# A change to a kernel

A Trainium2 kernel in raw Bass for eight cores. Each change is traced through the code before it is run; then its result is given, and at the end why.

## The inputs

From the reference program:

~~~python
kernel_name = 'mk_prb_d1_jaxref_1024_b3e958'
def setup_inputs(seed: int = 0):
    np.random.seed(seed)
    _w = jnp.asarray
    def _L0_attn_setup():
        import jax, jax.numpy as jnp
        import numpy as np
        EMBED_DIM = 1024
        NUM_HEADS = 16
        HEAD_DIM = EMBED_DIM // NUM_HEADS
        key = jax.random.key(seed)
        k1, k2, k3 = jax.random.split(key, 3)
        B, S, E = (2, 2048, EMBED_DIM)
        x = jax.random.normal(k1, (B, S, E), dtype=jnp.float32)
        w_qkv = jax.random.normal(k2, (3 * E, E), dtype=jnp.float32) * (1.0 / np.sqrt(E))
        w_out = jax.random.normal(k3, (E, E), dtype=jnp.float32) * (1.0 / np.sqrt(E))
        return {'x': x, 'w_qkv': w_qkv, 'w_out': w_out}
    _L0_attn_in = _L0_attn_setup()
    def _L0_ffn_setup():
        import jax, jax.numpy as jnp
        import numpy as np
        B, S, D, H, E, K = (4, 2048, 1024, 4096, 4, 2)
        key = jax.random.key(seed)
        ks = jax.random.split(key, 7)
        s1 = 1.0 / np.sqrt(D)
        s2 = 1.0 / np.sqrt(H)
        return {'x': jax.random.normal(ks[0], (B, S, D), jnp.float32), 'w1': jax.random.uniform(ks[1], (E, D, H), jnp.float32, -s1, s1), 'b1': jax.random.uniform(ks[2], (E, H), jnp.float32, -s1, s1), 'w2': jax.random.uniform(ks[3], (E, H, D), jnp.float32, -s2, s2), 'b2': jax.random.uniform(ks[4], (E, D), jnp.float32, -s2, s2), 'wr': jax.random.uniform(ks[5], (D, E), jnp.float32, -s1, s1), 'br': jax.random.uniform(ks[6], (E,), jnp.float32, -s1, s1)}
    _L0_ffn_in = _L0_ffn_setup()
    _d = {
        "L0_attn_x": _L0_attn_in["x"],
        "L0_attn_w_qkv": _L0_attn_in["w_qkv"],
        "L0_attn_w_out": _L0_attn_in["w_out"],
        "L0_ffn_w1": _L0_ffn_in["w1"],
        "L0_ffn_b1": _L0_ffn_in["b1"],
        "L0_ffn_w2": _L0_ffn_in["w2"],
        "L0_ffn_b2": _L0_ffn_in["b2"],
        "L0_ffn_wr": _L0_ffn_in["wr"],
        "L0_ffn_br": _L0_ffn_in["br"],
    }
    _x0 = _d["L0_attn_x"]
    _d["L0_attn_x"] = jax.random.normal(jax.random.fold_in(jax.random.key(seed), 1), (8, 2048, 1024), dtype=_x0.dtype)
    del _x0
    return _d
~~~

## The kernel

This version passes the check below. Parts that the changes do not touch are left out, as marked.

~~~python
import contextlib
import numpy as np
import concourse.bass as bass
import concourse.mybir as mybir
from concourse.bass_utils import run_bass_kernel_spmd
F32 = mybir.dt.float32
BF16 = mybir.dt.bfloat16
I32 = mybir.dt.int32
AF = mybir.ActivationFunctionType
ALU = mybir.AluOpType
AX = mybir.AxisListType
S = 2048
D = 1024
NE = 4
HID = 4096
NTS = 16
NDC = 8
NPAIR = 8
CAP = 1088
NT = 8
XS = 1152
NQT = 8
STEPS = [(hp, qt, s) for hp in range(NPAIR) for qt in range(NQT) for s in range(qt + 1)]
N_ST = len(STEPS)
PER_PAIR = N_ST // NPAIR
def is_last(i):
    return STEPS[i][2] == STEPS[i][1]
def is_first(i):
    return STEPS[i][2] == 0
def blocks_of(i):
    hp, qt, s = STEPS[i]
    return (2 * s, 256), (2 * s + 1, 128 if s == qt else 256)
def step_cost(i):
    return 0.9 if is_last(i) else 1.0
LAST_N = np.cumsum([is_last(i) for i in range(N_ST)]).tolist()
LOG_PIECES = [(ts, k) for ts in range(NTS) for k in range(NE)]
ROUTE = ("logits", "max", "cmp", "mask", "gate", "gate2", "gate3")
LATE = ("cum", "slot", "slot2", "high", "low", "scr", "B0", "B1", "B2", "B3", "B4",
        "A0a", "A0b", "A1a", "A1b", "A2a", "A2b", "A3a", "A3b")
N_LOG = 3 * len(LOG_PIECES) - 2
STEP_LATE = N_LOG + 11
NP = 6
P_MOVE = (198, 252)
I_GATHER = 234
def tile_groups():
    order = []
    for ts in range(NTS):
        order.append(("v", 0, ts))
        if ts % 4 == 3:
            order += [("k", 0, ts // 4), ("q", 0, ts // 4)]
    n_front = len(order)
    size = {"k": 8, "q": 8, "v": 8, "o": 8, "rank": 1, "list": 16, "x": 4}
    due, free = {}, {}
    for hp in range(1, NPAIR):
        for tt in range(4):
            due[("k", hp, tt)] = PER_PAIR * hp + tt * (2 * tt + 1) + 2 * tt
            due[("q", hp, tt)] = PER_PAIR * hp + tt * (2 * tt + 1)
            free[("k", hp, tt)] = free[("q", hp, tt)] = PER_PAIR * (hp - 1) - 2
    for ts in range(NTS):
        n = ts // 2
        due[("v", 1, ts)] = 4 * PER_PAIR + n * (n + 1) // 2 + n + 4
        free[("v", 1, ts)] = 0
    todo = sorted(due, key=lambda g: (due[g], g[0], g[2]))
    total = 8 * len(todo) + 72
    all_ = sum(step_cost(k) for k in range(N_ST))
    done, at, soon, now = {}, [None, 0], [], [0]
    n_qk, n_a, n_b, n_c = [[0] * (N_ST // 2 + 1) for _ in range(4)]
    def pull(n):
        got, end = 0, False
        while n > 0 and not end:
            if at[0] is None:
                ready = [x for x in todo if free[x] <= now[0]]
                if soon and not (ready and due[ready[0]] <= now[0] + 9):
                    g = soon.pop(0)
                else:
                    if not ready:
                        break
                    g = ready[0]
                    todo.remove(g)
                at[0], at[1] = g, 0
                order.append(g)
            at[1] += 1
            n, got = n - 1, got + 1
            if at[1] == size[at[0][0]]:
                done[at[0]] = now[0]
                at[0] = None
                end = True
        return got, end
    def need(step):
        late = [g for g in todo if due[g] <= step]
        left = size[at[0][0]] - at[1] if at[0] else 0
        return 8 * len(late) + left if late or at[0] and due.get(at[0], 999) <= step else 0
    pops, cum, n_list = 0, 0.0, 0
    for j in range(N_ST // 2 + 1):
        i = 2 * j
        now[0] = i
        while need(i + 3):
            got, _ = pull(1)
            n_qk[j] += got
            pops += got
        cum += sum(step_cost(k) for k in (i, i + 1) if k < N_ST)
        if i == N_LOG + 6:
            soon.append(("rank",))
            pops -= 1
        if i >= STEP_LATE + len(LATE) and n_list < NE:
            soon.append(("list", n_list))
            n_list += 1
            pops -= 16
        for b in range(3):
            if i == I_GATHER + 8 * b + 10:
                soon += [("x", t, half) for t in range(3 * b, 3 * b + 3) for half in range(2)]
                pops -= 24
        for k in (i - 8, i - 7):
            if k >= 7 * PER_PAIR and is_last(k) and STEPS[k][1] % 2 == 1:
                q = STEPS[k][1] // 2
                for ts in range(4 * q, 4 * q + 4):
                    for half in range(2):
                        todo.append(("o", ts, half))
                        due[todo[-1]], free[todo[-1]] = 999, 0
        want = max(0, int(round(total * min(1.0, cum / all_))) - pops, need(i + 7))
        if i >= 2 and is_first(i - 2) and not is_last(i - 2):
            n_a[j], _ = pull(want)
        elif i >= 2 and is_last(i - 2) or soon and soon[0][0] == "x" and at[0] is None:
            n_b[j], _ = pull(want)
        n_c[j], _ = pull(max(want - n_a[j] - n_b[j], 4 if soon and soon[0][0] == "x" else 0))
        pops += n_a[j] + n_b[j] + n_c[j]
    n_loop = len(order)
    todo += [("o", ts, half) for ts in range(NTS) for half in range(2)
             if ("o", ts, half) not in done and ("o", ts, half) not in todo and ("o", ts, half) != at[0]]
    for g in todo:
        free[g] = 0
    while todo or at[0]:
        pull(1)
    return order, size, n_front, n_loop, n_qk, n_a, n_b, n_c, done
ORDER, SIZE, N_FRONT, N_LOOP, N_QK, N_A, N_B, N_C, DONE_AT = tile_groups()
PLACE = {g: n for n, g in enumerate(ORDER)}
def kq_done(hp):
    gs = [(x, hp, tt) for x in "kq" for tt in range(4)]
    return max(DONE_AT.get(g, -2) for g in gs) + 2, max(PLACE[g] for g in gs)
BANK = {g: (0, 1, 5, 6)[n % 4] if n < N_FRONT else 0 if n < N_LOOP else (2, 3, 4, 0)[(n - N_LOOP) % 4]
        for n, g in enumerate(ORDER)}
def on_act(g):
    return g[0] == "v" and g[1] == 0 or g[0] == "o" and g[2] == 1 and PLACE[g] >= N_LOOP
def before_in_bank(n):
    same = [p for p in range(n) if BANK[ORDER[p]] == BANK[ORDER[n]]]
    return same[-1] if same else -1
EV_ACT = np.cumsum([on_act(g) for g in ORDER]).tolist()
EV_DVE = np.cumsum([not on_act(g) for g in ORDER]).tolist()
def finished(start, n):
    out, pos = [], 0
    for g in ORDER[N_FRONT:]:
        pos += SIZE[g[0]]
        if start < pos <= start + n:
            out.append(g)
    return out, start + n
def rows_done(j):
    start = sum(N_QK[:j]) + sum(N_A[:j]) + sum(N_B[:j]) + sum(N_C[:j])
    out, _ = finished(start, N_QK[j] + N_A[j] + N_B[j] + N_C[j])
    return [g[1] for g in out if g[0] == "o" and g[2] == 1]
def build_nc():
    nc = bass.Bass("TRN2", target_bir_lowering=False)
    x_h = nc.dram_tensor("x", [S, D], F32, kind="ExternalInput")
    wqk_h = nc.dram_tensor("wqk", [NPAIR, 128, 2048], F32, kind="ExternalInput")
    wv_h = nc.dram_tensor("wv", [2, 128, 4096], F32, kind="ExternalInput")
    wo_h = nc.dram_tensor("wo", [128, 8192], F32, kind="ExternalInput")
    w1_h = nc.dram_tensor("w1", [NE, D, HID], F32, kind="ExternalInput")
    b1_h = nc.dram_tensor("b1t", [128, 128], F32, kind="ExternalInput")
    w2_h = nc.dram_tensor("w2", [NE, HID, D], F32, kind="ExternalInput")
    b2_h = nc.dram_tensor("b2", [NE, D], F32, kind="ExternalInput")
    wr_h = nc.dram_tensor("wrt", [NE, D], F32, kind="ExternalInput")
    br_h = nc.dram_tensor("br", [NE], F32, kind="ExternalInput")
    y_h = nc.dram_tensor("y", [S, D], F32, kind="ExternalOutput")
    xn_h = nc.dram_tensor("xn_tm", [S, D], BF16, kind="Internal")
    crow_h = nc.dram_tensor("crow", [NE, D], F32, kind="Internal")
    y2 = y_h.ap().rearrange("n (h d) -> (n h) d", h=2)
    base = (nc.sbuf_base + 31) // 32 * 32
    def at(name, shape, dt, off):
        return nc.alloc_sbuf_tensor_at(name, shape, dt, offset=base + off)
    top = [0]
    def small(name, shape, dt=F32):
        size = 2 if dt == BF16 else 4
        for s in shape[1:]:
            size *= s
        t = at(name, shape, dt, top[0])
        top[0] += (size + 31) // 32 * 32
        return t
# ... lines 187 to 227 left out
    high = small("high", [128, 64])
    low = small("low", [128, 64])
# ... lines 230 to 241 left out
    SMALL = 10304
# ... lines 243 to 245 left out
    o_g = o_v + 49152
    o_qk = o_g + 8192
# ... lines 248 to 269 left out
    i128 = at("i128", [128, 128], I32, o_xg + 16384)
    amat = [at(f"amat{e}", [128, 2048], BF16, o_wv + 4096 * e) for e in range(NE)]
    bmat = at("bmat", [128, 5120], BF16, o_xg)
    scr = at("scr", [128, 1024], F32, o_xg + 10240)
    lst = at("lst", [128, 320], F32, o_xg + 14336)
    NXT = 12
    xt = [at(f"xt{t}", [128, 1024], F32, o) for t, o in
          enumerate([o_cat + 4096 * t for t in range(8)] + [o_p + 4096 * t for t in range(4)])]
    xnb = [at(f"xnb{i}", [128, 1024], BF16, (o_g if i < 4 else o_qk) + 2048 * i) for i in range(8)]
    xl = [at(f"xl{i}", [128, 1024], F32, o) for i, o in
          enumerate((o_g, o_g + 4096, o_cat + 24576, o_cat + 28672))]
    xr = [at(f"xr{i}", [128, 1024], F32, o) for i, o in enumerate((o_wp, o_wp + 4096, o_g, o_g + 4096))]
    w1b = [at(f"w1b{i}", [128, 4096], BF16, o_xn + 8192 * i) for i in range(4)]
    h_sb = at("h_sb", [128, 16 * CAP], BF16, o_v)
    b2bc = at("b2bc", [128, 1024], F32, o_v + 34816)
    cbc = at("cbc", [128, 1024], F32, o_v + 34816 + 4096)
    cful = at("cful", [128, 1024], F32, o_v + 34816 + 8192)
    yh = at("yh", [128, 512], F32, o_v + 34816 + 12288)
    cp = at("cp", [128, 512], F32, o_p + 16384)
    w2b = [at(f"w2b{i}", [128, 4096], BF16, o_qk + 8192 * i) for i in range(4)]
    yacc = at("yacc", [128, NT * 1024], F32, o_cat)
    xg = [at("xg0", [128, 8 * XS], BF16, o_xg), at("xg1", [128, 8 * XS], BF16, o_wv)]
    xstA = [at(f"xstA{i}", [128, 1024], BF16, o_g + 2048 * i) for i in range(3)]
    NB = 7
    xstB = [at(f"xstB{i}", [128, 1024], BF16, o_wv + 18432 + 2048 * i if i < 3 else o_g + 2048 * (i - 3))
            for i in range(NB)]
    assert o_xg + 18432 <= nc.sbuf_top - base, (o_xg + 18432, nc.sbuf_top - base)
    SC = [nc.alloc_psum_tensor(f"SC{i}", [128, 1024], F32) for i in range(3)]
    PC = nc.alloc_psum_tensor("PC", [128, 512], F32)
    PF = nc.alloc_psum_tensor("PF", [128, 512], F32)
    ACC = PC
    FB = [PF[:], PC[:], SC[0][:, 0:512], SC[0][:, 512:1024], SC[1][:, 0:512],
          SC[2][:, 0:512], SC[2][:, 512:1024]]
    PH = [SC[2][:, 0:512], SC[2][:, 512:1024], PC[:], PF[:]]
    PY = [SC[0][:], SC[1][:]]
    ctx = contextlib.ExitStack()
    def sem(name):
        return ctx.enter_context(nc.semaphore(name))
    s_con, s_b1, s_br, s_wr = sem("consts"), sem("b1"), sem("br"), sem("wr")
    s_x, s_xl = [sem(f"x{t}") for t in range(NXT)], [sem(f"xl{b}") for b in range(4)]
    s_wva, s_wv, s_wq, s_wo = sem("wv0a"), [sem("wv0"), sem("wv1")], [sem("wq0"), sem("wq1")], sem("wo")
    s_mv, s_r = sem("mean_var"), sem("rstd")
    s_xnb, s_xs, s_tin = sem("xnb_made"), [sem(f"xn_stored{b}") for b in range(8)], sem("xn_transposed")
    s_tea = sem("xn_evicted")
    s_g, s_gev, s_gea = sem("group_done"), sem("group_evicted_dve"), sem("group_evicted_act")
    s_lx = sem("logits_of_tile")
    s_qk, s_exp, s_msk, s_av = sem("scores"), sem("exp"), sem("masked"), sem("values")
    s_nb, s_ln, s_rcp, s_cat = sem("acc_copied"), sem("log_sum"), sem("inv_sum"), sem("cat_made")
    s_dif, s_ex, s_msk2, s_lists = sem("gate_dif"), sem("gate_exp"), sem("mask2_made"), sem("list_operands")
    s_idx, s_hp, s_hps, s_hidx = sem("idx_made"), sem("half_made"), sem("half_shifted"), sem("half_idx_made")
    s_xy, s_y0 = sem("x_in_y"), [sem(f"y0_{b}") for b in range(4)]
    s_ga, s_xz = [sem(f"gathA{t}") for t in range(3)], sem("xg_zeroed")
    s_gb, s_tr, s_xe = [sem(f"gathB{t}") for t in range(NB)], sem("rows_transposed"), sem("rows_evicted")
    s_w1, s_w2 = [sem(f"w1_{b}") for b in range(4)], [sem(f"w2_{b}") for b in range(4)]
    s_b2, s_cp, s_crow, s_cbc = sem("b2_row"), sem("cp_made"), sem("crow_stored"), sem("cbc_read")
    s_cful, s_yhf, s_yf = sem("cful_made"), sem("yh_final"), sem("y_final")
    s_h, s_gelu, s_py, s_pye = sem("h_done"), sem("gelu"), sem("py_done"), sem("py_evicted")
    s_sc, s_sch, s_scc = sem("scat"), sem("scat_half"), sem("scat_const")
    mv3 = mv[:].rearrange("p (t c) -> p t c", c=2)
    def v_pair(half, ts):
        return bass.AP(v_sb, ts * 1536 + half * 768, [[NTS * 1536, 128], [192, 4], [128, 2], [1, 64]])
    def p_of(i):
        if i % NP < 4:
            return p_fix[i % NP]
        return p_mov[sum(i >= m for m in P_MOVE)][i % NP - 4]
    class Stage:
        def __init__(self, slot0, chunks, half):
            self.slot0, self.chunks, self.half = slot0, chunks, half
            self.n = len(chunks)
            self.at = [sum(chunks[:k]) for k in range(self.n)]
            self.py = {}
            for step in range(8):
                for t in (["h"] if half else []) + list(range(NT)):
                    self.py[(step, t)] = len(self.py)
        def tile_q(self, e_, t):
            return e_ * 16 + self.slot0 // 128 + t
    main = Stage(0, (364, 364, 360), True)
    rest = Stage(1024, (512, 512), False)
    MAIN_PY = len(main.py)
# ... lines 349 to 351 left out
    def rows_before(first, e_):
        return 9 * (e_ - 1) if first else 27 + 8 * e_
    def turned(f, e_, u, hc):
        t = {1: 0, 2: 1, 3: 2, 4: 3, 5: 4, 6: 5, 7: 6, 12: 7, 13: 8}.get(hc, 9) if u else 9
        return t if e_ < NE - 1 and t < (9 if f else 8) else None
    def sp_b2(s, e_):
        s.dma_start(b2bc[:], bass.AP(b2_h, e_ * D, [[0, 128], [1, D]])).then_inc(s_b2, 16)
    def sp_crow(s, e_):
        s.wait_ge(s_cp, e_ + 1)
        for k in range(2):
            s.dma_start(bass.AP(crow_h, e_ * D + k * 512, [[512, 1], [1, 512]]),
                        cp[64 * k + 63:64 * k + 64, :]).then_inc(s_crow, 16)
        s.wait_ge(s_crow, 32 * (e_ + 1))
        s.dma_start(cbc[:], bass.AP(crow_h, e_ * D, [[0, 128], [1, D]])).then_inc(s_cbc, 16)
    def sp_ffn(s, st):
        f = st.half
        for e_ in range(NE):
            if f:
                sp_crow(s, e_)
                if e_ < NE - 1:
                    s.wait_ge(s_cful, e_ + 1)
                    sp_b2(s, e_ + 1)
            else:
                if e_ > 0:
                    s.wait_ge(s_pye, PY0[f] + st.py[(2 * e_ - 1, NT - 1)] + 1)
                s.dma_start(cbc[:], bass.AP(crow_h, e_ * D, [[0, 128], [1, D]])).then_inc(s_cbc, 16)
    def sp_prog(s):
        for ts in range(NTS):
# ... lines 380 to 389 left out
        for b in range(8):
            s.wait_ge(s_xs[b], 32)
        for ts in range(NTS):
            if ts >= 4:
                s.wait_ge(s_lx, ts - 3)
            s.dma_start(xl[ts % 4][:], x_h.ap()[ts * 128:(ts + 1) * 128, :]).then_inc(s_xl[ts % 4], 16)
        for ts in range(NTS):
            s.wait_ge(s_av, N_LOG + 2 * ts)
            s.dma_start(y_h.ap()[ts * 128:(ts + 1) * 128, :], x_h.ap()[ts * 128:(ts + 1) * 128, :]).then_inc(s_xy, 16)
        s.wait_ge(s_hp, 1)
# ... lines 400 to 407 left out
    def pool_wqk(g, hp):
        g.dma_start(wp[hp % 2][:], wqk_h.ap()[hp]).then_inc(s_wq[hp % 2], 16)
    def pool_wv(g, i):
        g.dma_start(wv[i][:], wv_h.ap()[i]).then_inc(s_wv[i], 16)
    def pool_w1(g, step, b):
        e_, u = divmod(step, 2)
        g.dma_start(w1b[b][:].rearrange("p (dc hh) -> p dc hh", hh=512),
                    w1_h.ap()[e_, :, u * 2048 + b * 512:u * 2048 + (b + 1) * 512]
                    .rearrange("(dc p) hh -> p dc hh", p=128)).then_inc(s_w1[b], 16)
    def pool_w2(g, step, b):
        e_, u = divmod(step, 2)
        r0 = u * 2048 + b * 512
        g.dma_start(w2b[b][:].rearrange("p (hc d2) -> p hc d2", d2=1024),
                    w2_h.ap()[e_, r0:r0 + 512, :].rearrange("(hc p) d2 -> p hc d2", p=128)).then_inc(s_w2[b], 16)
    def pool_gather(g, q, buf, sem_):
        g.indirect_dma_start(buf[:], None, xn_h.ap(), bass.IndirectOffsetOnAxis(idx_sb[:, q:q + 1], 0)
                             ).then_inc(sem_, 16)
    def pool_expert_rows(g, st, e_, ts):
        for t in ts:
            m = rows_before(st.half, e_) + t
            if m >= NB:
                g.wait_ge(s_tr, m - NB + 1)
            pool_gather(g, st.tile_q(e_, t), xstB[m % NB], s_gb[m % NB])
    def pool_scatter(g, q, src, sem_):
        g.indirect_dma_start(y_h.ap(), bass.IndirectOffsetOnAxis(idx_sb[:, q:q + 1], 0), src, None,
                             compute_op=ALU.add).then_inc(sem_, 16)
    def pool_const(g, e_, t):
        q = e_ * 16 + 8 + t
        if t == 0:
            g.indirect_dma_start(y_h.ap(), bass.IndirectOffsetOnAxis(uidx[:, q:q + 1], 0), cful[0:64, :],
                                 None, compute_op=ALU.add).then_inc(s_scc, 16)
        else:
            pool_scatter(g, q, cful[:], s_scc)
# ... lines 441 to 486 left out
    def pool_cat(g, m):
        hp, q = divmod(m, 4)
        g.wait_ge(s_rcp, m + 1)
        o = hp * S + q * 512
        g.tensor_tensor(cat[0:64, o:o + 512], nb[m % 2][0:64, 0:512], rcp[0:64, :], ALU.mult)
        g.tensor_tensor(cat[64:128, o:o + 512], nb[m % 2][64:128, 512:1024], rcp[64:128, :], ALU.mult).then_inc(s_cat)
        g.wait_ge(s_cat, m + 1)
    def pool_add_y(g, ts):
        for half in range(2):
            gr = ("o", ts, half)
            g.wait_ge(s_gea if on_act(gr) else s_gev, (EV_ACT if on_act(gr) else EV_DVE)[PLACE[gr]])
        g.dma_start(y_h.ap()[ts * 128:(ts + 1) * 128, :], xr[ts % 4][:], accum_op=ALU.add
                    ).then_inc(s_y0[ts % 4], 16)
    def pool_prog(g):
# ... lines 501 to 537 left out
                        pattern=[[1, 4], [-1, 4]], channel_multiplier=0)
        g.affine_select(out=tri_bf[:], in_=tri_bf[:], compare_op=ALU.is_ge, fill=0.0,
                        base=0, pattern=[[1, 128]], channel_multiplier=-1).then_inc(s_con)
        for ts in range(NTS):
            if ts == 12:
                pool_wqk(g, 1)
                pool_wv(g, 1)
            g.wait_ge(s_xnb, ts + 1)
            g.dma_start(xn_h.ap()[ts * 128:(ts + 1) * 128, :], xnb[ts % 8][:]).then_inc(s_xs[ts % 8], 16)
        rows = 0
        for i in range(N_ST):
            for k in (i - 7, i - 8):
                if 0 <= k and is_last(k) and STEPS[k][1] % 2 == 1 and k + (8 if STEPS[k][1] == 1 else 7) == i:
                    pool_cat(g, LAST_N[k] // 2 - 1)
            for hp in range(NPAIR - 2):
                if i == kq_done(hp)[0]:
                    g.wait_ge(s_g, kq_done(hp)[1] + 1)
                    pool_wqk(g, hp + 2)
            if i == I_GATHER:
                g.wait_ge(s_idx, 1)
                g.dma_start(wo[:], wo_h.ap()).then_inc(s_wo, 16)
            if i >= I_GATHER and (i - I_GATHER) % 8 == 0 and rows < 9:
                if rows:
                    g.wait_ge(s_g, PLACE[("x", rows - 1, 1)] + 1)
                for t in range(rows, rows + 3):
                    pool_gather(g, t, xstA[t % 3], s_ga[t % 3])
                rows += 3
                for k in range(3):
                    g.wait_ge(s_ga[k], 16 * (rows // 3))
            if i == kq_done(7)[0]:
                g.wait_ge(s_g, kq_done(7)[1] + 1)
                for b in range(4):
                    pool_w1(g, 0, b)
                g.wait_ge(s_xy, 16 * NTS)
            if i % 2 == 0 and i > kq_done(7)[0]:
                for ts in rows_done(i // 2 - 1):
                    pool_add_y(g, ts)
        for j in (N_ST // 2 - 1, N_ST // 2):
            for ts in rows_done(j):
                pool_add_y(g, ts)
        pool_cat(g, 31)
        added = [ts for j in range(N_ST // 2 + 1) for ts in rows_done(j)]
        for ts in range(len(added), NTS):
            if ts == max(12, len(added)):
                g.wait_ge(s_cat, 32)
                for b in range(4):
                    pool_w2(g, 0, b)
            pool_add_y(g, ts)
        g.wait_ge(s_hidx, 1)
        pool_ffn(g, main)
        with g.If(g.value_load(nmxi[0:1, 0:1]) > CAP - 1):
            pool_ffn(g, rest)
    cursor = [0, 0]
    def pe_group_mm(t, n):
        while n > 0:
            place, dc = cursor
            gr = ORDER[place]
            kind, b = gr[0], BANK[gr]
            if dc == 0:
                prev = before_in_bank(place)
                if prev >= 0:
                    t.wait_ge(s_gea if on_act(ORDER[prev]) else s_gev,
                              (EV_ACT if on_act(ORDER[prev]) else EV_DVE)[prev])
                if kind in "kq":
                    hp, tt = gr[1:]
                    t.wait_ge(s_wq[hp % 2], 16 * (hp // 2 + 1))
                    t.wait_ge(s_tea, 4 * tt + 4)
                if kind == "v":
                    half, ts = gr[1:]
                    t.wait_ge(s_wv[half] if half else s_wva, 16)
                    t.wait_ge(s_tea, ts + 1)
                if kind == "o":
                    t.wait_ge(s_wo, 16)
                    t.wait_ge(s_cat, 28 + gr[1] // 4 + 1)
                if kind == "x":
                    t.wait_ge(s_ga[gr[1] % 3], 16 * (gr[1] // 3 + 1))
                if kind == "rank":
                    t.wait_ge(s_msk2, 1)
                if kind == "list":
                    t.wait_ge(s_lists, gr[1] + 1)
            if kind == "rank":
                t.matmul(FB[0][:, 0:64], tri[:], mask2[:], start=True, stop=True)
                t.matmul(FB[0][:, 64:128], onesq[:], mask2[:], start=True, stop=True).then_inc(s_g)
            elif kind == "x":
                ch = gr[2] * 4 + dc
                m = t.matmul(FB[b][:, dc * 128:(dc + 1) * 128], xstA[gr[1] % 3][:, ch * 128:(ch + 1) * 128],
                             identb[:], start=True, stop=True)
                if dc == 3:
                    m.then_inc(s_g)
            elif kind == "list":
                e_, ts = gr[1], dc
                m = t.matmul(FB[b][:, 0:80], amat[e_][:, ts * 128:(ts + 1) * 128],
                             bmat[:, (ts * 4 + e_) * 80:(ts * 4 + e_ + 1) * 80], start=(ts == 0), stop=(ts == NTS - 1))
                if ts == NTS - 1:
                    m.then_inc(s_g)
            else:
                if kind == "v":
                    half, ts = gr[1:]
                    if (half, ts, dc) == (0, 0, 4):
                        t.wait_ge(s_wv[0], 16)
                    lhs = xn_fm[:, dc * S + ts * 128:dc * S + (ts + 1) * 128]
                    rhs = wv[half][:, dc * 512:(dc + 1) * 512]
                elif kind == "o":
                    ts, half = gr[1:]
                    lhs = cat[:, dc * S + ts * 128:dc * S + (ts + 1) * 128]
                    rhs = wo[:, dc * 1024 + half * 512:dc * 1024 + (half + 1) * 512]
                else:
                    hp, tt = gr[1:]
# ... lines 646 to 649 left out
                if dc == NDC - 1:
                    m.then_inc(s_g)
            cursor[1] += 1
            if cursor[1] == SIZE[kind]:
                cursor[0], cursor[1] = place + 1, 0
            n -= 1
    def pe_xn(t, ts):
        tb = SC[ts % 2]
        t.wait_ge(s_xnb, ts + 1)
        if ts >= 2:
            t.wait_ge(s_tea, ts - 1)
        for dc in range(NDC):
            m = t.matmul(tb[:, dc * 128:(dc + 1) * 128], xnb[ts % 8][:, dc * 128:(dc + 1) * 128],
                         identb[:], start=True, stop=True)
        m.then_inc(s_tin)
    def pe_scores(t, i):
# ... lines 666 to 670 left out
        else:
            for b in (5, 6):
                prev = max(p for p in range(N_FRONT) if BANK[ORDER[p]] == b)
                t.wait_ge(s_gea if on_act(ORDER[prev]) else s_gev,
                          (EV_ACT if on_act(ORDER[prev]) else EV_DVE)[prev])
        if is_first(i) or s % 2 == 0:
            t.wait_ge(s_gev, max(EV_DVE[PLACE[("k", hp, (2 * s + 1) // 4)]], EV_DVE[PLACE[("q", hp, qt // 2)]]))
        for u, (kb, n) in enumerate(blocks_of(i)):
            for h in range(2):
                m = t.matmul(SC[i % 3][:, h * 512 + u * 256:h * 512 + u * 256 + n],
                             k_sb[hp % 2][h * 64:h * 64 + 64, kb * 128:(kb + 1) * 128],
                             q_sb[hp % 2][h * 64:h * 64 + 64, (qt + 1) * 256 - n:(qt + 1) * 256],
                             start=True, stop=True)
        m.then_inc(s_qk)
    def pe_values(t, i):
        hp, qt, s = STEPS[i]
# ... lines 687 to 691 left out
        if on_act(g):
            t.wait_ge(s_gea, EV_ACT[PLACE[g]])
        else:
            t.wait_ge(s_gev, EV_DVE[PLACE[g]])
        if i == 0:
            prev = max(p for p in range(N_FRONT) if BANK[ORDER[p]] == 1)
            t.wait_ge(s_gea if on_act(ORDER[prev]) else s_gev,
                      (EV_ACT if on_act(ORDER[prev]) else EV_DVE)[prev])
        elif is_first(i):
# ... lines 701 to 719 left out
        for dc in range(NDC):
# ... lines 721 to 723 left out
    def pe_ffn(t, st):
# ... lines 725 to 728 left out
        for step in range(8):
            e_, u = divmod(step, 2)
            if u == 0 and f:
                t.wait_ge(s_xz, e_ + 1)
            elif u == 0:
                t.wait_ge(s_xe, rows_before(f, e_) + 8)
            for hc in range(16):
# ... lines 736 to 741 left out
                for k in range(n):
# ... lines 743 to 747 left out
                    elif i == 3:
                        last = max(p for p in range(len(ORDER)) if BANK[ORDER[p]] == 0)
                        t.wait_ge(s_gea if on_act(ORDER[last]) else s_gev,
                                  (EV_ACT if on_act(ORDER[last]) else EV_DVE)[last])
                    elif i == 2:
# ... lines 753 to 791 left out
        for ts in range(NTS):
# ... lines 793 to 820 left out
    def act_v_out(a, ts):
        gr = ("v", 0, ts)
        a.wait_ge(s_g, PLACE[gr] + 1)
        a.activation(v_pair(0, ts), FB[BANK[gr]].rearrange("p (a h c) -> p a h c", h=2, c=64),
                     AF.Identity).then_inc(s_gea)
    def act_o_out(a, gr):
        ts = gr[1]
        a.wait_ge(s_g, PLACE[gr] + 1)
        if ts >= 4:
            a.wait_ge(s_y0[ts % 4], 16 * (ts // 4))
        a.activation(xr[ts % 4][:, 512:1024], FB[BANK[gr]], AF.Identity).then_inc(s_gea)
    def act_xn_out(a, ts):
        a.wait_ge(s_tin, ts + 1)
        a.activation(bass.AP(xn_fm, ts * 128, [[NDC * S, 128], [S, NDC], [1, 128]]),
                     SC[ts % 2][:, 0:1024].rearrange("p (c t) -> p c t", t=128), AF.Identity).then_inc(s_tea)
    def act_rstd(a, ts):
        a.wait_ge(s_mv, ts + 1)
        a.activation(std_a[:, ts:ts + 1], mv3[:, ts:ts + 1, 1], AF.Ln, bias=ceps[:, 0:1])
        a.drain()
        a.activation(r_a[:, ts:ts + 1], std_a[:, ts:ts + 1], AF.Exp, scale=-0.5).then_inc(s_r)
    def act_exp(a, i):
        a.wait_ge(s_qk, i + 1)
        if i >= NP:
            a.wait_ge(s_av, i - NP + 1)
        if i == P_MOVE[0] + 4:
            a.wait_ge(s_lx, NTS)
        n = 384 if is_last(i) else 512
        a.activation(p_of(i)[:].rearrange("p (h c) -> p h c", h=2)[:, :, 0:n],
                     SC[i % 3][:].rearrange("p (h c) -> p h c", h=2)[:, :, 0:n],
                     AF.Exp, bias=cneg8[:, 0:1], scale=0.125).then_inc(s_exp)
    def act_log(a, m, h):
        b = nb[m % 2]
        if h == 0:
            a.wait_ge(s_nb, 2 * m + 2)
            if m >= 1:
                a.wait_ge(s_cat, m)
            a.activation(rcp[0:64, :], b[64:128, 0:512], AF.Ln)
        else:
            a.activation(rcp[64:128, :], b[0:64, 512:1024], AF.Ln).then_inc(s_ln)
    def act_inverse(a, m):
        a.wait_ge(s_ln, m + 1)
        a.activation(rcp[:], rcp[:], AF.Exp, scale=-1.0).then_inc(s_rcp)
    def act_sums(a, i):
        for d in range(4, 8):
            k = i - d
            if 0 <= k < N_ST and is_last(k) and STEPS[k][1] % 2 == 1:
                m = LAST_N[k] // 2 - 1
                at_ = {1: (5, 6, 7), 7: (4, 4, 5)}.get(STEPS[k][1], (4, 5, 6))
                if d == at_[0]:
                    act_log(a, m, 0)
                if d == at_[1]:
                    act_log(a, m, 1)
                if d == at_[2]:
                    act_inverse(a, m)
# ... lines 875 to 887 left out
    def act_prog(a):
# ... lines 889 to 891 left out
                act_rstd(a, m)
            if 1 <= m < NTS + 1:
                act_xn_out(a, m - 1)
            if m >= 3:
                act_v_out(a, m - 3)
        act_exp(a, 0)
        for i in range(N_ST):
            if i + 1 < N_ST:
                act_exp(a, i + 1)
            if i == N_LOG + 2:
                a.wait_ge(s_dif, 1)
                a.activation(exa[:], g2a[:], AF.Exp).then_inc(s_ex)
            act_sums(a, i)
        for i in range(N_ST, N_ST + 7):
            act_sums(a, i)
        for gr in ORDER[N_LOOP:]:
            if on_act(gr):
                act_o_out(a, gr)
        a.wait_ge(s_b1, 16)
# ... lines 911 to 918 left out
    cmpb4 = cmpb[:].rearrange("p (t e j) -> p t e j", e=4, j=4)
    def dve_logit(v, ts, k):
        v.drain()
        if k == 0:
            v.wait_ge(s_xl[ts % 4], 16 * (ts // 4 + 1))
        m = v.scalar_tensor_tensor(junk[:], xl[ts % 4][:], mv[:, 2 * ts:2 * ts + 1], wr_bc[:, k * 1024:(k + 1) * 1024],
                                   ALU.subtract, ALU.mult, accum_out=lraw[:, ts * 4 + k:ts * 4 + k + 1])
        if k == NE - 1:
            m.then_inc(s_lx)
    def dve_route(v, what):
# ... lines 929 to 977 left out
        if what == "slot":
            v.tensor_copy(nef[:], cumA[:, 60:64])
            v.tensor_tensor(cumB[:], cumA[:], totf[:], ALU.subtract)
            v.drain()
            v.tensor_reduce(nmxf[:], nef[:], AX.X, ALU.max)
            v.tensor_tensor(spf[:], spf[:], cumB[:], ALU.add)
            v.drain()
            v.tensor_copy(nmxi[:], nmxf[:])
        if what == "slot2":
            v.tensor_tensor(unf[:].rearrange("p (ts k) -> p ts k", k=4), bass.AP(tid_f, 0, [[16, 128], [1, 16], [0, 4]]),
                            bass.AP(nef, 0, [[4, 128], [0, 16], [1, 4]]), ALU.add)
# ... lines 989 to 991 left out
            v.tensor_tensor(spf[:], spf[:], unf[:], ALU.subtract)
            v.drain()
            v.tensor_tensor(spf[:], spf[:], mask2[:], ALU.mult)
            v.drain()
            v.tensor_tensor(posf[:], spf[:], unf[:], ALU.add)
        scr3 = scr[:].rearrange("p (q k) -> p q k", k=16)
        if what == "high":
            v.tensor_tensor(scr3, bass.AP(posf, 0, [[64, 128], [1, 64], [0, 16]]),
                            bass.AP(thr16, 0, [[16, 128], [0, 64], [1, 16]]), ALU.is_ge)
            v.drain()
            v.tensor_reduce(high[:], scr3, AX.X, ALU.add)
        if what == "low":
            v.scalar_tensor_tensor(low[:], high[:], -128.0, posf[:], ALU.mult, ALU.add)
        if what == "scr":
            v.tensor_tensor(scr3, bass.AP(high, 0, [[64, 128], [1, 64], [0, 16]]),
                            bass.AP(iota16, 0, [[16, 128], [0, 64], [1, 16]]), ALU.is_equal)
        b3 = bmat[:].rearrange("p (q c k) -> p q c k", c=5, k=16)
        if what == "B0":
            v.tensor_scalar_mul(b3[:, :, 0, :], scr3, tid_f[:, 0:1])
        if what == "B1":
            v.tensor_tensor(bass.AP(bmat, 16, [[5120, 128], [320, 16], [80, 4], [1, 16]]),
                            scr[:].rearrange("p (t e k) -> p t e k", e=4, k=16),
                            bass.AP(iota16, 0, [[16, 128], [1, 16], [0, 4], [0, 16]]), ALU.mult)
        if what in ("B2", "B3", "B4"):
            c = int(what[1]) - 2
            g = (g1, g2, g3)[c]
            v.tensor_tensor(b3[:, :, 2 + c, :], scr3, bass.AP(g, 0, [[64, 128], [1, 64], [0, 16]]), ALU.mult)
        if what[0] == "A":
            e_, t0 = int(what[1]), 8 * (what[2] == "b")
            if what == "A0a":
                v.wait_ge(s_av, P_MOVE[0])
            m = v.tensor_tensor(amat[e_][:, t0 * 128:(t0 + 8) * 128].rearrange("p (t j) -> p t j", j=128),
                                bass.AP(low, e_ + 4 * t0, [[64, 128], [4, 8], [0, 128]]),
# ... lines 1025 to 1041 left out
    def dve_half_lists(v):
        g3d = gate_sb[:].rearrange("p (e k) -> p e k", e=NE)
        v.tensor_scalar(not63[:], last63[:], -1.0, 1.0, ALU.mult, ALU.add)
        v.wait_ge(s_hps, 32)
        v.drain()
        v.tensor_scalar(hidx[:], hpf[:, 0:4], 2.0, upper[:, 0:1], ALU.mult, ALU.add).then_inc(s_hidx)
        v.tensor_scalar(hgate[:], hpf[:, 4:8], last63[:, 0:1], not63[:, 0:1], ALU.mult, ALU.add)
        v.tensor_scalar(g3d[:, :, 8], g3d[:, :, 8], from63[:, 0:1], None, ALU.mult)
        v.drain()
        v.tensor_scalar(homg[:], hgate[:], -1.0, 1.0, ALU.mult, ALU.add)
    def dve_group_out(v, gr):
        if on_act(gr):
            return
        v.wait_ge(s_g, PLACE[gr] + 1)
        bank = FB[BANK[gr]]
        if gr[0] in "kq":
            hp, tt = gr[1:]
            dst = (q_sb if gr[0] == "q" else k_sb)[hp % 2]
            v.tensor_copy(dst[:, tt * 512:(tt + 1) * 512], bank).then_inc(s_gev)
        elif gr[0] == "v":
            half, ts = gr[1:]
            v.tensor_copy(v_pair(half, ts), bank.rearrange("p (a h c) -> p a h c", h=2, c=64)).then_inc(s_gev)
        elif gr[0] == "o":
            ts, half = gr[1:]
            if ts >= 4:
                v.wait_ge(s_y0[ts % 4], 16 * (ts // 4))
            v.tensor_copy(xr[ts % 4][:, half * 512:(half + 1) * 512], bank).then_inc(s_gev)
# ... lines 1069 to 1071 left out
        elif gr[0] == "rank":
            v.tensor_copy(spf[:], FB[0][:, 0:64])
            v.tensor_copy(totf[:], FB[0][:, 64:128]).then_inc(s_gev)
        else:
            v.tensor_copy(lst[:, gr[1] * 80:(gr[1] + 1) * 80], bank[:, 0:80]).then_inc(s_gev)
            if PLACE[gr] == max(PLACE[("list", e_)] for e_ in range(NE)):
                dve_lists(v)
    def dve_mask(v, i):
        v.wait_ge(s_exp, i + 1)
        d = p_of(i)[:].rearrange("p (b c) -> p b c", b=4)[:, :, 0:128]
        v.tensor_tensor(d, d, bass.AP(tri_bf, 0, [[128, 128], [0, 4], [1, 128]]), ALU.mult).then_inc(s_msk)
    def dve_acc(v, i):
        n = LAST_N[i] - 1
        m, half = divmod(n, 2)
        if m >= 2:
            v.wait_ge(s_cat, m - 1)
        v.wait_ge(s_av, i + 1)
        v.tensor_copy(bass.AP(nb[m % 2], half * 256, [[1024, 128], [512, 2], [1, 256]]),
                      ACC[:].rearrange("p (h c) -> p h c", h=2)).then_inc(s_nb)
# ... lines 1091 to 1113 left out
    def dve_const(v, e_):
        v.wait_ge(s_cbc, 16 * (e_ + 1))
        v.wait_ge(s_scc, 16 * 8 * e_)
        v.tensor_tensor(cful[:], cbc[:], b2bc[:], ALU.add).then_inc(s_cful)
        for k in range(2):
            m = v.scalar_tensor_tensor(yh[64 * k:64 * k + 64, :], cbc[64 * k:64 * k + 64, 512 * k:512 * k + 512],
                                       homg[64 * k:64 * k + 64, e_:e_ + 1], yh[64 * k:64 * k + 64, :],
                                       ALU.mult, ALU.add)
        m.then_inc(s_yhf)
# ... lines 1123 to 1164 left out
    def dve_zero(v, e_):
        v.drain()
        v.memset(bass.AP(xg[e_ % 2], CAP - 1, [[8 * XS, 128], [XS, 8], [1, 1]]), 0.0).then_inc(s_xz)
    def dve_turned(v, f, e_, tile):
        m = rows_before(f, e_) + tile
        v.wait_ge(s_tr, m + 1)
        v.tensor_copy(bass.AP(xg[e_ % 2], tile * 128, [[8 * XS, 128], [XS, 8], [1, 128]]),
                      PY[m % 2].rearrange("p (c t) -> p c t", t=128)).then_inc(s_xe)
    def dve_item(v, i):
        if i % 3 == 0 and i // 3 < len(LOG_PIECES):
            dve_logit(v, *LOG_PIECES[i // 3])
        if N_LOG <= i < N_LOG + len(ROUTE):
            dve_route(v, ROUTE[i - N_LOG])
        if STEP_LATE <= i < STEP_LATE + len(LATE):
            dve_route(v, LATE[i - STEP_LATE])
    def dve_prog(v):
        front = ORDER[:N_FRONT]
        for m in range(NTS + 1):
            if m < NTS:
                v.wait_ge(s_x[m % NXT], 16 * (m // NXT + 1))
                for h in range(2):
                    v.bn_stats(bst[:, (m % 4) * 12 + h * 6:(m % 4) * 12 + h * 6 + 6],
                               xt[m % NXT][:, h * 512:(h + 1) * 512])
                v.drain()
                v.bn_aggr(mv[:, 2 * m:2 * m + 2],
                          bst[:, (m % 4) * 12:(m % 4) * 12 + 12].rearrange("p (h c) -> p h c", c=6)).then_inc(s_mv)
            if m >= 1:
                ts = m - 1
                v.wait_ge(s_r, ts + 1)
                if ts >= 8:
                    v.wait_ge(s_tin, ts - 7)
                    v.wait_ge(s_xs[ts % 8], 16)
                v.tensor_scalar(xnb[ts % 8][:], xt[ts % NXT][:], mv[:, 2 * ts:2 * ts + 1], r_a[:, ts:ts + 1],
                                ALU.subtract, ALU.mult).then_inc(s_xnb)
# ... lines 1199 to 1213 left out
        for j in range(N_ST // 2 + 1):
            i = 2 * j
            out, pos = finished(pos, N_QK[j] + N_A[j])
            for gr in out:
                dve_group_out(v, gr)
            if j and is_last(i - 2):
                dve_acc(v, i - 2)
            if i < N_ST and is_last(i):
                dve_mask(v, i)
            out, pos = finished(pos, N_B[j])
            for gr in out:
                dve_group_out(v, gr)
            if j and is_last(i - 1):
                dve_acc(v, i - 1)
            out, pos = finished(pos, N_C[j])
            for gr in out:
                dve_group_out(v, gr)
            if i < N_ST and is_last(i + 1):
                dve_mask(v, i + 1)
            if i < N_ST:
                dve_item(v, i)
                dve_item(v, i + 1)
            if i == I_GATHER + 16:
                dve_half_lists(v)
        dve_zero(v, 0)
        out, pos = finished(pos, 10 ** 6)
        for gr in out:
            dve_group_out(v, gr)
        dve_ffn(v, main)
        v.drain()
        with v.If(v.value_load(nmxi[0:1, 0:1]) > CAP - 1):
            v.tensor_scalar(omg[:], gate_sb[:], -1.0, None, ALU.mult)
            v.drain()
            dve_ffn(v, rest)
    with nc.Block() as blk:
# ... lines 1249 to 1252 left out
        blk.scalar(act_prog)
    return nc, ctx
_CACHE = {}
def kernel(L0_attn_x, L0_attn_w_qkv, L0_attn_w_out, L0_ffn_w1, L0_ffn_b1,
# ... lines 1257 to 1282 left out
~~~

## The check

Each version is built for the chip and then run in the instruction-level simulator with its race detector on. The run must end, and the outputs must be finite and agree with the reference within bounds. A version can fail by a data race, a semaphore race, a deadlock, NaN or inf, wrong values, a read of memory that it has not written, or a refusal by the build. The simulator fills memory that was never written with NaN and refuses most reads of bytes that still belong to an earlier tile.

## Change 1, to the kernel above

~~~diff
--- before.py
+++ after.py
@@ -35,13 +35,18 @@
 LAST_N = np.cumsum([is_last(i) for i in range(N_ST)]).tolist()
 LOG_PIECES = [(ts, k) for ts in range(NTS) for k in range(NE)]
 ROUTE = ("logits", "max", "cmp", "mask", "gate", "gate2", "gate3")
-LATE = ("cum", "slot", "slot2", "high", "low", "scr", "B0", "B1", "B2", "B3", "B4",
+LATE = ("cum", "slot", "slot2", "high", "high2", "scr", "B0", "B1", "B2", "B3", "B4",
         "A0a", "A0b", "A1a", "A1b", "A2a", "A2b", "A3a", "A3b")
-N_LOG = 3 * len(LOG_PIECES) - 2
-STEP_LATE = N_LOG + 11
+LOG0 = 6
+def log_piece(i):
+    n, at = divmod(i - LOG0, 5)
+    return 2 * n + at // 2 if i >= LOG0 and at in (0, 2) and 2 * n + at // 2 < len(LOG_PIECES) else None
+N_LOG = LOG0 + 5 * len(LOG_PIECES) // 2 - 2
+STEP_LATE = N_LOG + 2 * len(ROUTE)
 NP = 6
-P_MOVE = (198, 252)
-I_GATHER = 234
+P_MOVE = (174, 252)
+I_GATHER = (230, 254)
+X_TILES = (range(0, 4), range(4, 9))
 def tile_groups():
     order = []
     for ts in range(NTS):
@@ -61,7 +66,7 @@
         due[("v", 1, ts)] = 4 * PER_PAIR + n * (n + 1) // 2 + n + 4
         free[("v", 1, ts)] = 0
     todo = sorted(due, key=lambda g: (due[g], g[0], g[2]))
-    total = 8 * len(todo) + 72
+    total = 8 * len(todo) + 64
     all_ = sum(step_cost(k) for k in range(N_ST))
     done, at, soon, now = {}, [None, 0], [], [0]
     n_qk, n_a, n_b, n_c = [[0] * (N_ST // 2 + 1) for _ in range(4)]
@@ -69,8 +74,8 @@
         got, end = 0, False
         while n > 0 and not end:
             if at[0] is None:
-                ready = [x for x in todo if free[x] <= now[0]]
-                if soon and not (ready and due[ready[0]] <= now[0] + 9):
+                ready = [x for x in todo if free[x] <= now[0] and (now[0] >= 8 or x[0] == "v")]
+                if soon and (soon[0][0] != "x" or not ready or due[ready[0]] > now[0] + 9):
                     g = soon.pop(0)
                 else:
                     if not ready:
@@ -99,19 +104,19 @@
             n_qk[j] += got
             pops += got
         cum += sum(step_cost(k) for k in (i, i + 1) if k < N_ST)
-        if i == N_LOG + 6:
+        if i == N_LOG + 10:
             soon.append(("rank",))
             pops -= 1
-        if i >= STEP_LATE + len(LATE) and n_list < NE:
+        if i >= STEP_LATE + 2 * len(LATE) and n_list < NE:
             soon.append(("list", n_list))
             n_list += 1
             pops -= 16
-        for b in range(3):
-            if i == I_GATHER + 8 * b + 10:
-                soon += [("x", t, half) for t in range(3 * b, 3 * b + 3) for half in range(2)]
-                pops -= 24
+        for b in range(2):
+            if i == I_GATHER[b] + 10:
+                soon += [("x", t, half) for t in X_TILES[b] for half in range(2)]
+                pops -= 8 * len(X_TILES[b])
         for k in (i - 8, i - 7):
-            if k >= 7 * PER_PAIR and is_last(k) and STEPS[k][1] % 2 == 1:
+            if k >= 7 * PER_PAIR and is_last(k) and STEPS[k][1] == 1:
                 q = STEPS[k][1] // 2
                 for ts in range(4 * q, 4 * q + 4):
                     for half in range(2):
@@ -289,7 +294,8 @@
     w2b = [at(f"w2b{i}", [128, 4096], BF16, o_qk + 8192 * i) for i in range(4)]
     yacc = at("yacc", [128, NT * 1024], F32, o_cat)
     xg = [at("xg0", [128, 8 * XS], BF16, o_xg), at("xg1", [128, 8 * XS], BF16, o_wv)]
-    xstA = [at(f"xstA{i}", [128, 1024], BF16, o_g + 2048 * i) for i in range(3)]
+    xstA = [at(f"xstA{i}", [128, 1024], BF16, o) for i, o in
+            enumerate([o_g, o_g + 2048, o_g + 4096, o_g + 6144, o_qk + 4096, o_qk + 6144])]
     NB = 7
     xstB = [at(f"xstB{i}", [128, 1024], BF16, o_wv + 18432 + 2048 * i if i < 3 else o_g + 2048 * (i - 3))
             for i in range(NB)]
@@ -318,7 +324,7 @@
     s_dif, s_ex, s_msk2, s_lists = sem("gate_dif"), sem("gate_exp"), sem("mask2_made"), sem("list_operands")
     s_idx, s_hp, s_hps, s_hidx = sem("idx_made"), sem("half_made"), sem("half_shifted"), sem("half_idx_made")
     s_xy, s_y0 = sem("x_in_y"), [sem(f"y0_{b}") for b in range(4)]
-    s_ga, s_xz = [sem(f"gathA{t}") for t in range(3)], sem("xg_zeroed")
+    s_ga, s_xz = [sem(f"gathA{t}") for t in range(9)], sem("xg_zeroed")
     s_gb, s_tr, s_xe = [sem(f"gathB{t}") for t in range(NB)], sem("rows_transposed"), sem("rows_evicted")
     s_w1, s_w2 = [sem(f"w1_{b}") for b in range(4)], [sem(f"w2_{b}") for b in range(4)]
     s_b2, s_cp, s_crow, s_cbc = sem("b2_row"), sem("cp_made"), sem("crow_stored"), sem("cbc_read")
@@ -332,6 +338,8 @@
         if i % NP < 4:
             return p_fix[i % NP]
         return p_mov[sum(i >= m for m in P_MOVE)][i % NP - 4]
+    def x_place(t):
+        return t if t < 6 else t - 6
     class Stage:
         def __init__(self, slot0, chunks, half):
             self.slot0, self.chunks, self.half = slot0, chunks, half
@@ -544,7 +552,6 @@
                 pool_wv(g, 1)
             g.wait_ge(s_xnb, ts + 1)
             g.dma_start(xn_h.ap()[ts * 128:(ts + 1) * 128, :], xnb[ts % 8][:]).then_inc(s_xs[ts % 8], 16)
-        rows = 0
         for i in range(N_ST):
             for k in (i - 7, i - 8):
                 if 0 <= k and is_last(k) and STEPS[k][1] % 2 == 1 and k + (8 if STEPS[k][1] == 1 else 7) == i:
@@ -553,20 +560,21 @@
                 if i == kq_done(hp)[0]:
                     g.wait_ge(s_g, kq_done(hp)[1] + 1)
                     pool_wqk(g, hp + 2)
-            if i == I_GATHER:
+            if i == I_GATHER[0]:
                 g.wait_ge(s_idx, 1)
+            if i == I_GATHER[1]:
+                g.wait_ge(s_qk, 7 * PER_PAIR)
+                g.wait_ge(s_g, PLACE[("x", 3, 1)] + 1)
+            if i in I_GATHER:
+                for t in X_TILES[I_GATHER.index(i)]:
+                    pool_gather(g, t, xstA[x_place(t)], s_ga[t])
+                for t in X_TILES[I_GATHER.index(i)]:
+                    g.wait_ge(s_ga[t], 16)
+            if i == I_GATHER[0]:
                 g.dma_start(wo[:], wo_h.ap()).then_inc(s_wo, 16)
-            if i >= I_GATHER and (i - I_GATHER) % 8 == 0 and rows < 9:
-                if rows:
-                    g.wait_ge(s_g, PLACE[("x", rows - 1, 1)] + 1)
-                for t in range(rows, rows + 3):
-                    pool_gather(g, t, xstA[t % 3], s_ga[t % 3])
-                rows += 3
-                for k in range(3):
-                    g.wait_ge(s_ga[k], 16 * (rows // 3))
             if i == kq_done(7)[0]:
                 g.wait_ge(s_g, kq_done(7)[1] + 1)
-                for b in range(4):
+                for b in range(2):
                     pool_w1(g, 0, b)
                 g.wait_ge(s_xy, 16 * NTS)
             if i % 2 == 0 and i > kq_done(7)[0]:
@@ -578,6 +586,8 @@
         pool_cat(g, 31)
         added = [ts for j in range(N_ST // 2 + 1) for ts in rows_done(j)]
         for ts in range(len(added), NTS):
+            if ts in (8, 10):
+                pool_w1(g, 0, ts // 2 - 2)
             if ts == max(12, len(added)):
                 g.wait_ge(s_cat, 32)
                 for b in range(4):
@@ -610,7 +620,7 @@
                     t.wait_ge(s_wo, 16)
                     t.wait_ge(s_cat, 28 + gr[1] // 4 + 1)
                 if kind == "x":
-                    t.wait_ge(s_ga[gr[1] % 3], 16 * (gr[1] // 3 + 1))
+                    t.wait_ge(s_ga[gr[1]], 16)
                 if kind == "rank":
                     t.wait_ge(s_msk2, 1)
                 if kind == "list":
@@ -620,7 +630,7 @@
                 t.matmul(FB[0][:, 64:128], onesq[:], mask2[:], start=True, stop=True).then_inc(s_g)
             elif kind == "x":
                 ch = gr[2] * 4 + dc
-                m = t.matmul(FB[b][:, dc * 128:(dc + 1) * 128], xstA[gr[1] % 3][:, ch * 128:(ch + 1) * 128],
+                m = t.matmul(FB[b][:, dc * 128:(dc + 1) * 128], xstA[x_place(gr[1])][:, ch * 128:(ch + 1) * 128],
                              identb[:], start=True, stop=True)
                 if dc == 3:
                     m.then_inc(s_g)
@@ -898,7 +908,7 @@
         for i in range(N_ST):
             if i + 1 < N_ST:
                 act_exp(a, i + 1)
-            if i == N_LOG + 2:
+            if i == N_LOG + 6:
                 a.wait_ge(s_dif, 1)
                 a.activation(exa[:], g2a[:], AF.Exp).then_inc(s_ex)
             act_sums(a, i)
@@ -998,9 +1008,9 @@
         if what == "high":
             v.tensor_tensor(scr3, bass.AP(posf, 0, [[64, 128], [1, 64], [0, 16]]),
                             bass.AP(thr16, 0, [[16, 128], [0, 64], [1, 16]]), ALU.is_ge)
-            v.drain()
+        if what == "high2":
             v.tensor_reduce(high[:], scr3, AX.X, ALU.add)
-        if what == "low":
+            v.drain()
             v.scalar_tensor_tensor(low[:], high[:], -128.0, posf[:], ALU.mult, ALU.add)
         if what == "scr":
             v.tensor_tensor(scr3, bass.AP(high, 0, [[64, 128], [1, 64], [0, 16]]),
@@ -1056,6 +1066,9 @@
         bank = FB[BANK[gr]]
         if gr[0] in "kq":
             hp, tt = gr[1:]
+            if gr == next(g for g in ORDER if g[0] in "kq" and g[1] == 1):
+                for b in range(4, 8):
+                    v.wait_ge(s_xs[b], 32)
             dst = (q_sb if gr[0] == "q" else k_sb)[hp % 2]
             v.tensor_copy(dst[:, tt * 512:(tt + 1) * 512], bank).then_inc(s_gev)
         elif gr[0] == "v":
@@ -1171,12 +1184,11 @@
         v.tensor_copy(bass.AP(xg[e_ % 2], tile * 128, [[8 * XS, 128], [XS, 8], [1, 128]]),
                       PY[m % 2].rearrange("p (c t) -> p c t", t=128)).then_inc(s_xe)
     def dve_item(v, i):
-        if i % 3 == 0 and i // 3 < len(LOG_PIECES):
-            dve_logit(v, *LOG_PIECES[i // 3])
-        if N_LOG <= i < N_LOG + len(ROUTE):
-            dve_route(v, ROUTE[i - N_LOG])
-        if STEP_LATE <= i < STEP_LATE + len(LATE):
-            dve_route(v, LATE[i - STEP_LATE])
+        if log_piece(i) is not None:
+            dve_logit(v, *LOG_PIECES[log_piece(i)])
+        n = (i - N_LOG) // 2
+        if i >= N_LOG and i % 2 == 0 and n < len(ROUTE) + len(LATE):
+            dve_route(v, (ROUTE + LATE)[n])
     def dve_prog(v):
         front = ORDER[:N_FRONT]
         for m in range(NTS + 1):
@@ -1233,7 +1245,7 @@
             if i < N_ST:
                 dve_item(v, i)
                 dve_item(v, i + 1)
-            if i == I_GATHER + 16:
+            if i == I_GATHER[1]:
                 dve_half_lists(v)
         dve_zero(v, 0)
         out, pos = finished(pos, 10 ** 6)
~~~

### Trace

**1. Hunks, in order.**
- Constants: `LATE` has "high2" in place of "low"; `log_piece`, `LOG0`; new `N_LOG`, `STEP_LATE`, `P_MOVE`, `I_GATHER` (now a pair), `X_TILES`.
- `tile_groups`: total, the `now[0] >= 8 or x[0] == "v"` filter, soon-list priority, dates of rank/list/x, in-loop "o" groups only for qt 1.
- `xstA`: six places, two of them in `o_qk`.
- `s_ga`: nine semaphores. `x_place` is new.
- Pool: gather blocks at 230 and 254, `wo` after the gathers, `pool_w1` split between b 0,1 and b 2,3.
- PE: x waits and operand. ACT: gate exp at `N_LOG + 6`.
- DVE: high/high2, a `s_xs` wait before the first hp 1 k/q eviction, `dve_item`, date of `dve_half_lists`.

**2. Numbers.** PER_PAIR = 36 and N_ST = 288. `N_LOG = 6 + 160 - 2 = 164`, `STEP_LATE = 178`. Log pieces fall at 6, 8, 11, 13, ..., 161, 163 (piece 63: n = 31, at = 2), so all 64 are issued before item 164. ROUTE runs at 164, 166, ..., 176, and LATE at 178, ..., 214, with A0a at 200. All are even, and `(ROUTE + LATE)[n]` gives 26 items. No piece is skipped.

**3. high/high2.** Does high2 read `scr` undrained, since `v.drain()` left "high"? In the earlier version "high" fell at 204 and "low" at 205, back to back in one iteration, and "low" read `high` straight after its reduce with no drain between the printed lines. The head of `dve_route` is left out. High2 now stands one iteration after "high", and at 184 and 186 other DVE work may lie between. The internal drain between reduce and `low` is printed. The Trainium skill's VectorE page says a same-engine read-after-write needs such separation, so the unseen head must supply it for the earlier "high"/"low" pair; the same head serves high2.

**4. P_MOVE[0] = 174.** 174 % 6 = 0, so the first step using the second moving buffer is 178, exactly where `if i == P_MOVE[0] + 4` waits `s_lx` 16. DVE issues the last logit in iteration 162, so that wait is met. A0a waits `s_av` 174 at DVE item 200, freeing the first moving pair before `amat` is written. `amat[2:]` over `wv[1]` comes at 208 and later, after the half-1 v groups (last due 183), which DVE itself evicts.

**5. Rank.** It is queued at 174, and its eviction precedes `dve_item(174)` ("gate2"), so `mask2` must be made by "gate" (172). The lines making it are left out; the item called "mask" (170) is the natural place, and nothing printed contradicts this. "cum" at 178 needs the eviction. With `want` positive (about 4.5 per iteration, and `need` keeps it positive near 176 because hp 5 and the last v tiles fall due), a group under way finishes by 176 and rank is pulled by 178, before that iteration's item. That is three iterations, as many as before (196, 198, 200 against item 201).

**6. Gate exp.** ACT waits `s_dif` at loop i = 170, after `act_exp(171)`. DVE in iteration 170 needs at most exp 171 (`dve_mask(171)`, a last step), which is already issued. In the earlier version ACT stopped at 192 after exp 193, while DVE iteration 194 needs exp 194; `s_dif` must therefore come from items up to "mask", which is 170 or earlier here. No cycle.

**7. Lists.** A3b is item 214; lists are queued at 216, 218, 220, 222. PE waits `s_lists`, incremented in earlier DVE iterations. Priority over urgent k/q groups only lengthens the `while need(i + 3)` loop. `s_idx` follows the last list eviction, near 224, and Pool waits for it at 230.

**8. First hp 1 evictions.** `xnb[4..7]` use `o_qk + 2048 * i`, that is `o_qk+8192..16384`. Earlier, logit 0 at step 0 waited `s_xl`, and SP loads `xl` only after all `s_xs` reach 32. With logits from 6 that order is later; the new wait for `s_xs[4..7]` at 32 restores it, and both increments of each semaphore (ts b and b+8) are needed. The wait sits in DVE order ahead of every hp 1 copy. This implies odd-hp buffers at `o_qk+8192` and even-hp ones at `o_qk..8192` (declarations left out).

**9. Second gather.** Tiles 4..8 go to places 4, 5, 0, 1, 2. Places 4 and 5 are `o_qk+4096..8192`, an even-hp buffer by step 8. Does hp 6 still read it? `g.wait_ge(s_qk, 7 * PER_PAIR)` = 252 means that scores 0..251 completed, so no. Places 0..2 are free after `s_g >= PLACE[("x", 3, 1)] + 1`. The third `p_mov` pair, used from 256, is 4096 bytes and may be the other hp 6 buffer; its address is left out, so no clash can be shown.

**10. Does Pool block at 254?** `dve_acc(257)` has m = 29 and waits `s_cat` 28, and Pool makes cat 27 at its i = 258, behind the wait for x(3,1). If x(3,1) were planned past 258, PE, DVE and Pool would form a cycle. At 240 pops drops by 32, so `want` is about 36; with x at the head, n_b and n_c each finish a group, up to two per iteration. Eight halves end near 248; k/q tiles with due up to now+9 (k1 at 257 from 248 on) shift this little. It ends before 258.

**11. Rows added in the loop.** Pool takes `rows_done(i // 2 - 1)` only for `i > kq_done(7)[0]`. Could a row finish earlier and be lost? "o" groups enter todo at 262 (k = 254), behind all k/q entries. The 576 base matmuls reach their target near 258, so kq_done is about 260 or 262, and rows from iteration 262 are read at 264. If k3 ended at 262 itself, step 260 is neither first nor last, so only n_c pulls, one group, and no row can finish there. Nothing is missed.

**12. xr against xstA.** xr[2] and xr[3] lie on `o_g`. At 262 at most a group or so of o(0,*) starts; from 264 x goes first because due 999 exceeds now+9. The ten halves end about 276, ahead of o(2,*) in s_g order, and evictions wait s_g. Tile 8 is evicted inside the loop, before `dve_zero`.

**13. Rest.** x evictions into `xg[0]` from 240 follow the lists, whose results DVE has already consumed. `s_ga[t]` gets one increment of 16 and waits of 16. `added` holds at most four rows, so ts 8 and 10 both occur and load w1 b = 2 and 3, into `xn_fm` space freed by the s_g wait. `wo` still follows `s_idx`. `dve_half_lists` at 254 is an even step, so it runs.

**14. Weighing.** No printed line yields a certain fault. The riskiest new access is the gather into `o_qk+4096..8192`, closed by `g.wait_ge(s_qk, 7 * PER_PAIR)`; the remaining doubt is the unseen address of the third moving pair and the unseen maker of `s_msk2`. The forecast is a pass.

Verdict before the run: it passes the check (chance of passing: 75 in 100).

### Result

The version passed the check. It also gave the right result on a Trainium2 chip.

## Why change 1 passed

A near version failed with a data race:

~~~text
RaceCondition: Single-core race (core 0)
WRITE(k1_103) without proper synchronization with prior op READ(xnb6_153) that updates xn_stored6 to 32, but this WRITE only waited on xn_stored6 >= 16. The prior op is SDMA packets on SWDGE queue 0 (qPoolDynamic) engines 0,1,2,3,4,5,6,7,8,9,10,11,12,13,14,15 (#19 on engine 0).
Prior Instruction I-396 :  PL DMACopy out=[dt.bfloat16@xn_tm_set+1835008:[[1024, 128], [1, 1024]]] in=[dt.bfloat16@xnb6_153_set:[[1024, 128], [1, 1024]]] queue=qPoolDynamic mode=Copy oob_is_err=True cce_op=AluOpType.bypass single_packet=False ant_dge_precooked=False  update:S[xn_stored6]+=16
[cut]
~~~

From that version to this one:

~~~diff
--- before.py
+++ after.py
@@ -75,6 +75,6 @@
         while n > 0 and not end:
             if at[0] is None:
-                ready = [x for x in todo if free[x] <= now[0]]
-                if soon and not (ready and due[ready[0]] <= now[0] + 9):
+                ready = [x for x in todo if free[x] <= now[0] and (now[0] >= 8 or x[0] == "v")]
+                if soon and (soon[0][0] != "x" or not ready or due[ready[0]] > now[0] + 9):
                     g = soon.pop(0)
                 else:
@@ -1067,4 +1067,7 @@
         if gr[0] in "kq":
             hp, tt = gr[1:]
+            if gr == next(g for g in ORDER if g[0] in "kq" and g[1] == 1):
+                for b in range(4, 8):
+                    v.wait_ge(s_xs[b], 32)
             dst = (q_sb if gr[0] == "q" else k_sb)[hp % 2]
             v.tensor_copy(dst[:, tt * 512:(tt + 1) * 512], bank).then_inc(s_gev)
~~~

The easiest break is the reuse of `xnb[4..7]` by the hp 1 k/q buffers. `xnb[6]` starts at `o_qk + 12288`; the message shows `k1_103` writing bytes that the store from `xnb6_153` still reads.

The code stores each `xnb[b]` twice (ts b and b + 8), and each store adds 16 to `s_xs[b]`. The printed front loop of DVE waits only `v.wait_ge(s_xs[ts % 8], 16)`, which covers the first store. That is the message's ">= 16" against "updates xn_stored6 to 32".

Before change 1, DVE got the full order indirectly: `dve_logit` for piece 0, in iteration 0, waits `s_xl`, and SP loads `xl` only after every `s_xs` reaches 32. The first hp 1 copy came after it, because iteration 0 plans 4 of the group's 8 matmuls.

With `LOG0 = 6` that logit moves to iteration 6. In the near version a k1 group, due 36, was the first chosen and would end about iteration 2.

Two edits restore the order. `for b in range(4, 8): v.wait_ge(s_xs[b], 32)` stands before the first hp 1 k/q copy and covers all later ones through DVE order. `now[0] >= 8 or x[0] == "v"` also keeps those groups out of the plan until iteration 8, so DVE copies them after the logit's wait in iteration 6. Each edit alone is not run.

The trace in hindsight. The forecast was right. Step 8 decided it: it found the moved logit and the two increments per semaphore. It did not follow the `now[0] >= 8` filter, which gives a second protection.

Step 14 ranked the gather into `o_qk+4096..8192` as riskiest, though the near run broke at `xnb[6]`. The message confirms step 8's inference that an hp 1 buffer overlaps `xnb[6]`.

Steps 3 and 5 rested on left-out lines of `dve_route`, steps 8 and 9 on unprinted addresses. Steps 7, 10, 11 and 12 used estimated dates. The simulator pass settles the doubts about the third `p_mov` pair and the maker of `s_msk2` for the checker; the chip's result was reported separately as right.

To carry over. When work is moved later on an engine, check which semaphore waits it carried for other buffers, and whether a reused staging buffer's last store, not just its first, is still waited for before the overwrite.
